# A change to a kernel

A Trainium2 kernel in Tile. Each change is traced through the code before it is run; then its result is given, and at the end why.

## The inputs

From the reference program:

~~~python
kernel_name = 'mk_decoder_postln_d2_seqx_r8_e9dd71'
~~~

The reference program's inputs, by name, type and shape:

~~~text
x: float32 [4, 256, 256]
ctx_1024: float32 [4, 256, 128]
fside_BxSx2_0: float32 [4, 256, 2]
L0_attn_Wq: float32 [256, 1024]
L0_attn_Wk: float32 [256, 1024]
L0_attn_Wv: float32 [256, 2048]
L0_attn_Wg: float32 [256, 2048]
L0_attn_Ws: float32 [256, 1024]
L0_attn_Wo: float32 [2048, 256]
L0_attn_g_norm_weight: float32 [128]
L0_xattn_in_proj_w: float32 [256, 128]
L0_xattn_conv_w: float32 [256, 4]
L0_xattn_conv_b: float32 [256]
L0_xattn_x_proj_w: float32 [40, 256]
L0_xattn_dt_proj_w: float32 [256, 8]
L0_xattn_dt_proj_b: float32 [256]
L0_xattn_A_log: float32 [256, 16]
L0_xattn_D: float32 [256]
L0_ffn_w_router: float32 [64, 256]
L0_ffn_wg: float32 [64, 256, 176]
L0_ffn_wv: float32 [64, 256, 176]
L0_ffn_wo: float32 [64, 176, 256]
L0_ffn_swg: float32 [256, 176]
L0_ffn_swv: float32 [256, 176]
L0_ffn_swo: float32 [176, 256]
L1_attn_wq: float32 [256, 256]
L1_attn_bq: float32 [256]
L1_attn_wk: float32 [256, 256]
L1_attn_bk: float32 [256]
L1_attn_wv: float32 [256, 256]
L1_attn_bv: float32 [256]
L1_attn_wo: float32 [256, 256]
L1_attn_bo: float32 [256]
L1_xattn_Wq: float32 [256, 256]
L1_xattn_Wkv: float32 [128, 512]
L1_xattn_Wout: float32 [256, 256]
L1_xattn_bout: float32 [256]
L1_ffn_c_fc: float32 [256, 1024]
L1_ffn_c_proj: float32 [256, 1024]
~~~

## The kernel

This version passes the check below. Parts that the changes do not touch are left out, as marked.

~~~python
from contextlib import ExitStack
import numpy as np
import concourse.bass as bass
import concourse.tile as tile
from concourse import mybir
from concourse._compat import with_exitstack
F32 = mybir.dt.float32
AF = mybir.ActivationFunctionType
ALU = mybir.AluOpType
AX = mybir.AxisListType
PSUM = bass.MemoryType.PSUM
P = 128
B, S, D = 4, 256, 256
NT = B * S // P
KD = D // P
EPS = 1e-5
MAGIC = 12582912.0
DX = D + 8
C_ID, C_MASK, C_BLK, C_IND, C_EXP, C_END = 0, 128, 512, 640, 648, 777
def constants():
    c = np.zeros((P, C_END), np.float32)
    i = np.arange(P)
    tri = (i[:, None] <= i[None, :]).astype(np.float32)
    c[:, C_ID:C_ID + P] = np.eye(P, dtype=np.float32)
    c[:, C_MASK:C_MASK + 128] = tri
    c[:, C_MASK + 128:C_MASK + 256] = 1.0
    c[:, C_MASK + 256:C_MASK + 384] = tri
    c[:, C_BLK:C_BLK + P] = i[:, None] // 16 == i[None, :] // 16
    c[:, C_IND:C_IND + 8] = i[:, None] // 16 == np.arange(8)[None, :]
    c[:, C_EXP:C_EXP + 64] = np.arange(64)
    c[:, C_EXP + 64:C_EXP + 128] = np.arange(64) * P
    c[:, C_EXP + 128] = i
    return c
class Net:
    def __init__(self, ctx, tc, a, out):
        self.tc, self.nc, self.a, self.out = tc, tc.nc, a, out
        nc = self.nc
        self.cpool = ctx.enter_context(tc.tile_pool(name="const", bufs=1))
# ... lines 39 to 67 stand in the diff
            self.nc.vector.tensor_copy(out, in_)
        else:
            self.nc.scalar.copy(out, in_)
    def mm(self, out, pairs):
        n = len(pairs)
        for i, (l, r) in enumerate(pairs):
            self.nc.tensor.matmul(out, lhsT=l, rhs=r, start=i == 0, stop=i == n - 1)
    def layernorm(self, ts, res):
        mv = self.ln_moments(res)
        self.ln_apply(ts, res, mv, self.ln_root(mv, len(ts)))
    def ln_moments(self, res):
        st = self.small.tile([P, 8, 6], F32, name="ln_st")
        mv = self.small.tile([P, 8, 2], F32, name="ln_mv")
        for i, r in enumerate(res):
            self.nc.vector.bn_stats(st[:, i, :], r)
            self.nc.vector.bn_aggr(mv[:, i, :], st[:, i, :])
        return mv
    def ln_root(self, mv, n):
        rs = self.small.tile([P, 8], F32, name="ln_rs")
        self.nc.scalar.activation(rs[:, :n], mv[:, :n, 1], AF.Sqrt, bias=self.eps)
        return rs
    def ln_apply(self, ts, res, mv, rs):
        n = len(ts)
        self.nc.vector.reciprocal(rs[:, :n], rs[:, :n])
        for i, t in enumerate(ts):
            self.nc.vector.tensor_scalar(
                self.x[t], res[i], mv[:, i, 0:1], rs[:, i:i + 1], ALU.subtract, ALU.mult
            )
    def transpose_x(self, b, pool, tag):
        nc = self.nc
        ps = pool.tile([P, KD, 2, P], F32, tag=tag, name=f"xtp{b}")
        for k in range(KD):
# ... lines 100 to 110 stand in the diff
        self.nc.sync.dma_start(out=t, in_=src.partition_broadcast(P))
        return t
    def l0_attn(self):
        nc, tc, a = self.nc, self.tc, self.a
        DK, DV, M, HH = 64, 128, 64, 8
        NS, DC, DR = 16, 4, 8
        NR, N2 = DR + 2 * NS, 2 * S
        tok = [slice(t * P, (t + 1) * P) for t in range(2)]
        with ExitStack() as ctx:
            wp = ctx.enter_context(tc.tile_pool(name="w0", bufs=1))
            p1 = ctx.enter_context(tc.tile_pool(name="a1", bufs=1))
            p2 = ctx.enter_context(tc.tile_pool(name="a2", bufs=2))
# ... lines 123 to 128 stand in the diff
                for n in names:
                    src, cols = a["L0_attn_W" + n], {"s": 512, "q": 512, "k": 512, "v": 1024, "g": 1024}.get(n)
# ... lines 131 to 140 stand in the diff
            def bank(name, shape=(512,)):
                return ps_g.tile([P, *shape], F32, tag="g", name=name)
            def slots(b, w, E, t):
# ... lines 144 to 164 stand in the diff
                    for z in range(2):
                        r = slice(z * 64, z * 64 + 64)
                        self.mm(ps[z][:, cs], [(lT[r, j, i], rT[r, j, t])])
                sb = [p2.tile([P, 384], F32, name="at", bufs=6) for _ in range(2)]
                for z in range(2):
                    nc.vector.tensor_mul(sb[z], ps[z], self.mask)
                return sb
            def over_i(out0, out1, m, rhs):
                self.mm(out0, [(m[:, 0:128], rhs(0))])
# ... lines 174 to 183 stand in the diff
                    nc.scalar.copy(xp[:, :, DC - 1:], ps)
                    acc = du[hf][c].rearrange("p (b s) -> p b s", s=S)
# ... lines 186 to 221 stand in the diff
                    st["bcs"][q] = bc
# ... lines 223 to 229 stand in the diff
                    row(q)
                    dA = pw.tile([P, N2], F32, name="dA", bufs=6)
                    nc.scalar.activation(dA, delta[hf][c], AF.Exp, scale=Am[:, c, n:n + 1])
                    if c == 0:
                        st["hs"][q] = pw.tile([P, 2, N2], F32, name="h", bufs=5)
                    nc.gpsimd.tensor_mul(st["hs"][q][:, c, :], du[hf][c], st["bcs"][q][:, 0, :])
                    nc.gpsimd.memset(dA.rearrange("p (b s) -> p b s", s=S)[:, :, 0:1], 0.0)
                    st["dAs"][i] = dA
                    st["given"] += 1
            def sums(lag):
                while len(st["sums"]) > lag:
                    hf, h = st["sums"].pop(0)
                    nc.gpsimd.dma_start(out=yssm[hf], in_=h, accum_op=ALU.add)
            def take(k):
                for _ in range(k):
                    i = st["done"]
                    if i == st["given"]:
                        return
                    hf, n, c = order[i]
                    q = i // 2
                    h = st["hs"][q][:, c, :]
                    nc.vector.tensor_tensor_scan(h, st["dAs"][i], h, 0.0, ALU.mult, ALU.add)
                    nc.vector.tensor_mul(h, h, st["bcs"][q][:, 1, :])
                    st["done"] += 1
                    if c:
                        st["sums"].append((hf, st["hs"][q]))
                        sums(1 if q + 1 < 2 * NS else 0)
                        row(q + 3)
            def gate_silu(b):
                gs = []
                for c in range(2):
                    g = p2.tile([P, S], F32, name="gz")
                    nc.scalar.activation(g, self.x[2 * b + c], AF.Silu)
                    gs.append(g)
                return gs
            def gate_mul(b, gs):
                assert st["done"] >= 2 * NS * (b // 2 + 1) + 2 * (b < 2)
                for c in range(2):
                    y = yssm[b // 2][:, c, b % 2 * S:b % 2 * S + S]
                    nc.vector.tensor_mul(y, y, gs[c])
            def gate_turn(b):
                ps = bank("yT", (2, D))
                for t in range(2):
                    for c in range(2):
                        l0 = b % 2 * S + t * P
                        nc.tensor.transpose(ps[:, t, c * P:(c + 1) * P], yssm[b // 2][:, c, l0:l0 + P], self.ident)
                res = []
                for t in range(2):
                    r = p2.tile([P, D], F32, tag="gz", name="res_s")
                    nc.vector.tensor_add(r, self.x[2 * b + t], ps[:, t, :])
                    res.append(r)
                return res, self.ln_moments(res)
            def gate_end(b, res, mv, rs):
                self.ln_apply([2 * b, 2 * b + 1], res, mv, rs)
                ps = bank("xtp", (KD, 2, P))
                for k in range(KD):
                    for j in range(2):
# ... lines 287 to 327 stand in the diff
                    es.append(e)
                ET = p1.tile([P, 4, S], F32, name="ET")
                for j in range(0, 4, 2):
                    ps = bank("et", (2, 2, P))
                    for i in range(2):
                        for t in range(2):
                            nc.tensor.transpose(ps[:, i, t, :], E[:, t, (j + i) * P:(j + i + 1) * P], self.ident)
                    nc.scalar.copy(ET[:, j:j + 2, :].rearrange("p j s -> p (j s)"), ps.rearrange("p i t s -> p (i t s)"))
                for t in range(2):
                    m = self.small.tile([P, HH], F32, name="mx")
                    nc.vector.tensor_reduce(m, es[t], AX.X, ALU.max)
                    nc.vector.tensor_sub(es[t], es[t], m.unsqueeze(2).to_broadcast([P, HH, M]))
                v, gs = (p1.tile([P, 2, HH * DV], F32, name=nm) for nm in ("v", "gs"))
                def values(t, c):
                    ps = bank("vg")
                    self.mm(ps, [(self.xT[b][:, k, tok[t]], w["v"][:, k, c * 512:c * 512 + 512]) for k in range(KD)])
                    nc.scalar.copy(v[:, t, c * 512:(c + 1) * 512], ps)
                def gates(t, c):
# ... lines 346 to 376 stand in the diff
                wts = [causal(ET, rT, j) for j in range(2)]
                def read(j):
                    for z in range(2):
                        h = 2 * j + z
# ... lines 381 to 432 stand in the diff
                        for i in range(4):
                            nc.tensor.transpose(ps[:, i, :], gs[:, t, (j + i) * DV:(j + i + 1) * DV], self.ident)
                        dst = ogT[:, j:j + 4, tok[t]]
                        if j:
                            nc.vector.tensor_scalar(dst, ps, gnw, None, ALU.mult)
                        else:
# ... lines 439 to 446 stand in the diff
                    self.mm(ps, [(ogT[:, h, tok[t]], w["o"][:, h, :]) for h in range(HH)])
                    r = p2.tile([P, D], F32, name="res") if hf else self.x[2 * b + t]
                    nc.vector.tensor_add(r, self.x[2 * b + t], ps)
                    res.append(r)
                gated = None
                if hf:
# ... lines 453 to 461 stand in the diff
    def l0_ffn(self, wpool):
        nc, tc, a = self.nc, self.tc, self.a
        NE, K, F, G = 64, 6, 176, 4
        FH = F // 2
        NOV, MAXOV = 4, self.MAXOV
        U32 = mybir.dt.uint32
        with ExitStack() as ctx:
            p1 = ctx.enter_context(tc.tile_pool(name="m1", bufs=1))
            p2 = ctx.enter_context(tc.tile_pool(name="m2", bufs=2))
            p3 = ctx.enter_context(tc.tile_pool(name="m3", bufs=3))
            pg = ctx.enter_context(tc.tile_pool(name="mg", bufs=2))
            ps_g = ctx.enter_context(tc.tile_pool(name="m_g", bufs=2, space=PSUM))
            ps_t = ctx.enter_context(tc.tile_pool(name="m_t", bufs=2, space=PSUM))
            ps_o = ctx.enter_context(tc.tile_pool(name="m_o", bufs=2, space=PSUM))
            wr, swg, swv, swo = (self.w[n] for n in ("wr", "swg", "swv", "swo"))
            xs, ys = self.xs, self.ys
# ... lines 478 to 480 left out
            def over_tiles(v):
                return v.unsqueeze(1).to_broadcast([P, NT, NE])
            xp = p1.tile([P, NT, DX], F32, name="xp")
            for t in range(NT):
                nc.scalar.copy(
                    xp[:, t, 0:D].rearrange("p (k j) -> p k j", k=KD), self.x[t].rearrange("p (j k) -> p k j", k=KD)
                )
                nc.gpsimd.tensor_scalar(xp[:, t, D + 6:DX], iota_p.to_broadcast([P, 2]), float(t * P), 6.0, ALU.add, ALU.mult)
            own = p1.tile([P, NE + NOV], F32, name="own")
            nc.gpsimd.tensor_scalar(own[:, 0:NE], e_base, iota_p, 1.0, ALU.add, ALU.add)
            nc.gpsimd.tensor_scalar(own[:, NE:], e_base[:, 0:NOV], own[:, NE - 1:NE], float(P), ALU.add, ALU.add)
            sc, cw, eq, pre, key = (p1.tile([P, NT, NE], F32, name=n) for n in ("sc", "cw", "eq", "pre", "key"))
            sel = p1.tile([P, NT + 1, NE], F32, name="sel")
            selc = p1.tile([P, NT + 1, NE], F32, name="selc")
            ps = ps_t.tile([P, NT, NE], F32, tag="t", name="lg")
            for t in range(NT):
                sl = slice((t % 2) * P, (t % 2) * P + P)
                self.mm(ps[:, t, :], [(self.xT[t // 2][:, k, sl], wr[:, k, :]) for k in range(KD)])
            mx = self.small.tile([P, NT], F32, name="rmx")
            nc.vector.tensor_reduce(mx, ps, AX.X, ALU.max)
            nc.vector.tensor_sub(sc, ps, mx.unsqueeze(2).to_broadcast([P, NT, NE]))
            nc.scalar.activation(sc, sc, AF.Exp)
            nc.vector.tensor_reduce(mx, sc, AX.X, ALU.add)
            nc.vector.reciprocal(mx, mx)
            nc.vector.tensor_mul(sc, sc, mx.unsqueeze(2).to_broadcast([P, NT, NE]))
            m8 = self.small.tile([P, NT, 8], F32, name="m8")
            for t in range(NT):
                nc.vector.max(m8[:, t, :], sc[:, t, :])
            s = sel[:, 0:NT, :]
            last = m8[:, :, K - 1:K].to_broadcast([P, NT, NE])
            nc.vector.tensor_tensor(s, sc, last, ALU.is_gt)
            nc.vector.tensor_tensor(eq, sc, last, ALU.is_equal)
            nc.vector.tensor_reduce(mx, s, AX.X, ALU.add)
# ... lines 514 to 524 left out
            n_e, more, upto, past = (p1.tile([P, NE], F32, name=n) for n in ("n_e", "more", "upto", "past"))
# ... lines 526 to 559 left out
                at = p2.tile([P, 2], U32, name="at")
# ... lines 561 to 568 left out
            def give(y, xg, key):
                n = xg.shape[1]
                f = p2.tile([P, G, K], F32, name="cmp")
                r = p2.tile([P, G], F32, name="cmp_n")
                to = p3.tile([P, G], U32, name="to")
                nc.vector.tensor_tensor(f[:, 0:n], xg[:, :, D:D + K], key.unsqueeze(2).to_broadcast([P, n, K]), ALU.is_gt)
                nc.vector.tensor_reduce(r[:, 0:n], f[:, 0:n], AX.X, ALU.add)
                nc.vector.tensor_tensor(to[:, 0:n], r[:, 0:n], xg[:, :, D + 6], ALU.add)
                for i in range(n):
                    put = nc.gpsimd.indirect_dma_start(
                        out=ys, out_offset=bass.IndirectOffsetOnAxis(ap=to[:, i:i + 1], axis=0),
                        in_=y[:, i, :], in_offset=None, bounds_check=B * S * K - 1, oob_is_err=False,
                    )
                    for other in back:
                        tc.declare_no_dep(put.ins, other.ins, reason="rows of their own")
                    back.append(put)
# ... lines 585 to 598 left out
            def experts(xg, ws):
# ... lines 600 to 604 left out
                xT = p3.tile([P, 2, KD, P], F32, name="xgT")
# ... lines 606 to 637 left out
            for g in range(NE // G):
                es = slice(g * G, (g + 1) * G)
# ... lines 640 to 653 left out
            def beyond(i):
# ... lines 655 to 663 left out
                if i < NOV:
                    key = own[:, NE + i:NE + i + 1]
                else:
                    key = p2.tile([P, 1], F32, name="key_o")
# ... lines 668 to 697 left out
    def l1_attn(self):
        nc, tc, a = self.nc, self.tc, self.a
        with ExitStack() as ctx:
            p1 = ctx.enter_context(tc.tile_pool(name="l1", bufs=1))
            p2 = ctx.enter_context(tc.tile_pool(name="l2", bufs=2))
# ... lines 703 to 713 left out
            for b in range(B):
                xT = self.xT[b]
# ... lines 716 to 764 left out
    def project(self, o, w, bias, t, pool, ps, tag):
        nc = self.nc
        pt = ps.tile([P, 2, P], F32, tag=tag, name="prt")
        for c in range(2):
            nc.tensor.transpose(pt[:, c, :], o[:, c * P:(c + 1) * P], self.ident)
        oT = pool.tile([P, 2, P], F32, name="oT")
        self.evac(oT, pt)
        pp = ps.tile([P, D], F32, tag=tag, name="prp")
        self.mm(pp, [(oT[:, c, :], w[:, c, :]) for c in range(2)])
        r = pool.tile([P, D], F32, name="res_p", bufs=4)
        nc.gpsimd.tensor_add(r, self.x[t], bias)
        nc.vector.tensor_add(r, r, pp)
        return r
    def l1_xattn(self):
        nc, tc, a = self.nc, self.tc, self.a
        H, HD, HP = 32, 8, 32
        SCALE = float(np.float32(1.0) / np.sqrt(np.float32(HD)))
        TWO_PI_HI, TWO_PI_LO = 6.28125, float(2 * np.pi - 6.28125)
        with ExitStack() as ctx:
            p1 = ctx.enter_context(tc.tile_pool(name="c1", bufs=1))
            p2 = ctx.enter_context(tc.tile_pool(name="c2", bufs=2))
            p3 = ctx.enter_context(tc.tile_pool(name="c3", bufs=3))
            ps_q = ctx.enter_context(tc.tile_pool(name="c_q", bufs=4, space=PSUM))
            ps_k = ctx.enter_context(tc.tile_pool(name="c_k", bufs=3, space=PSUM))
            ps_v = ctx.enter_context(tc.tile_pool(name="c_v", bufs=1, space=PSUM))
            wq, wkv, wo, bo, ctxT, pos = (self.w[n] for n in ("wq2", "wkv2", "wo2", "bo2", "ctxT", "pos"))
            ctxT = ctxT[:, 0, :]
# ... lines 792 to 815 left out
            def rope(src, t, pad):
                raw = p3.tile([P, H, 4, 2], F32, name="raw")
                nc.scalar.copy(raw.rearrange("p h f i -> p (h f i)"), src)
                dst = pad[:, :, 0:HD].rearrange("p h (f i) -> p h f i", i=2)
# ... lines 820 to 828 left out
            def bank(name, shape):
                return ps_q.tile([P, *shape], F32, tag="q", name=name)
            def turned(dst, pad, g):
                pt = bank("pt", (2, 2, P))
# ... lines 833 to 839 left out
            def prepare(b):
                kT, qT = (p3.tile([P, 8, S], F32, name=n) for n in ("kT2", "qT2"))
# ... lines 842 to 855 left out
                mx = p3.tile([P, 2, H], F32, name="mx2")
                return kT, v, qT, mx
            def logits(u, up, s):
                ws = [None] * 4
                for i in range(0, 4, 2):
                    now = []
                    if u:
                        kT, _, qT, _ = u
                        for j in (i, i + 1):
                            now.append((ps_k.tile([P, 2, S], F32, tag="k", name="lgk"), kT, qT, j))
                    if up:
                        kT, _, qT, _ = up
# ... lines 868 to 881 left out
            def place(u):
                _, _, qT, mx = u
                pt = bank("pm", (2, P))
# ... lines 885 to 900 left out
            def output(b, oT):
                res = []
                for t in range(2):
                    o = p2.tile([P, H, HD], F32, name="o2")
                    rs = p3.tile([P, H], F32, name="rs2")
                    for q in range(2):
                        pt = bank("pto", (16, HP))
# ... lines 908 to 912 left out
                        hs = slice(16 * q, 16 * q + 16)
# ... lines 914 to 918 left out
            us = [prepare(0), prepare(1)]
# ... lines 920 to 923 left out
            last, po = None, None
            for b in range(B):
                oT = p1.tile([P, 8, S], F32, name="oT2")
                for s in range(8):
                    steps = logits(us[b], us[b + 1] if b + 1 < B else None, s)
                    if last:
                        u, bl, sl, wl, oTl = last
                        if sl % 2 == 0:
                            po = ps_v.tile([P, 2, S], F32, name="po2")
# ... lines 933 to 952 left out
    def l1_ffn(self):
        nc, tc = self.nc, self.tc
        w1, w2 = self.w["cfc"], self.w["cpj"]
        NH = 1024
        with ExitStack() as ctx:
            p2 = ctx.enter_context(tc.tile_pool(name="f2", bufs=2))
            ps_h = ctx.enter_context(tc.tile_pool(name="f_h", bufs=2, space=PSUM))
            ps_t = ctx.enter_context(tc.tile_pool(name="f_t", bufs=2, space=PSUM))
            ps_o = ctx.enter_context(tc.tile_pool(name="f_o", bufs=2, space=PSUM))
            for b in range(B):
                res = []
                for i in range(2):
                    t = 2 * b + i
                    ph = ps_h.tile([P, NH], F32, name="ph")
                    for n in range(2):
                        sl = slice(n * 512, n * 512 + 512)
                        self.mm(ph[:, sl], [(self.xT[b][:, k, i * P:(i + 1) * P], w1[:, k, sl]) for k in range(KD)])
                    h = p2.tile([P, NH], F32, name="hr")
# ... lines 971 to 975 left out
                    nc.vector.tensor_scalar(xm, xm, EPS, None, ALU.max)
                    nc.vector.reciprocal(iv, xm)
                    nc.vector.tensor_scalar(h, h, iv, 255.0, ALU.mult, ALU.mult)
                    nc.vector.tensor_scalar(h, h, MAGIC, MAGIC, ALU.add, ALU.subtract)
                    nc.vector.tensor_scalar(xm, xm, 1.0 / 255.0, None, ALU.mult)
                    hT = p2.tile([P, NH // P, P], F32, name="hT")
                    for q in range(0, NH // P, 4):
                        pt = ps_t.tile([P, 4, P], F32, name="fpt")
                        for j in range(4):
                            nc.tensor.transpose(pt[:, j, :], h[:, (q + j) * P:(q + j + 1) * P], self.ident)
                        self.evac(hT[:, q:q + 4, :], pt)
                    po = ps_o.tile([P, D], F32, name="fpo")
                    self.mm(po, [(hT[:, j, :], w2[:, j, :]) for j in range(NH // P)])
                    r = p2.tile([P, D], F32, name="res_f", bufs=4)
                    nc.vector.scalar_tensor_tensor(r, po, xm, self.x[t], ALU.mult, ALU.add)
                    res.append(r)
# ... lines 992 to 995 left out
    def ternary(self, w, ps_o):
        nc = self.nc
        wf = w.rearrange("p k m -> p (k m)")
        sc = self.small.tile([P, 1], F32, name="tsc")
        iv = self.small.tile([P, 1], F32, name="tiv")
        nc.vector.tensor_reduce(sc, wf, AX.X, ALU.add, apply_absolute_value=True)
        ps = ps_o.tile([P, D], F32, tag="o", name="po")
        self.mm(ps[:, 0:1], [(self.ones, sc)])
        nc.vector.tensor_scalar(sc, ps[:, 0:1], 1.0 / (P * wf.shape[1]), EPS, ALU.mult, ALU.max)
        nc.vector.reciprocal(iv, sc)
# ... lines 1006 to 1029 stand in the diff
            ("wr", "L0_ffn_w_routerT"), ("swg", "L0_ffn_swg"), ("swv", "L0_ffn_swv"),
            ("wq1", "L1_attn_wqT"), ("wk1", "L1_attn_wkT"), ("wv1", "L1_attn_wvT"), ("wo1", "L1_attn_woT"),
            ("wq2", "L1_xattn_Wq"), ("wkv2", "L1_xattn_Wkv"), ("wo2", "L1_xattn_Wout"),
            ("cfc", "L1_ffn_c_fc"), ("cpj", "L1_ffn_c_projT"),
        ):
            w[name] = self.load(p, name, a[key])
        n = a["L0_ffn_swo"].shape[0] // 2
        w["swo"] = p.tile([n, 2, D], F32, name="swo")
        nc.sync.dma_start(out=w["swo"], in_=a["L0_ffn_swo"].rearrange("(p f) d -> p f d", p=n))
        for name, key in (("bk1", "L1_attn_bk"), ("bv1", "L1_attn_bv"), ("bo1", "L1_attn_bo"), ("bo2", "L1_xattn_bout")):
            w[name] = self.load_row(p, name, a[key])
        w["bq1"] = p.tile([P, 2], F32, name="bq1")
        nc.sync.dma_start(out=w["bq1"], in_=a["L1_attn_bq"].rearrange("(c p) -> p c", p=P))
        w["pos"] = p.tile([P, NT, 2], F32, name="pos")
        nc.sync.dma_start(out=w["pos"], in_=a["fside_BxSx2_0"].rearrange("(t p) c -> p t c", p=P))
    def run(self):
        tc = self.tc
        self.l0_attn()
        with tc.tile_pool(name="w_l1", bufs=1) as w1p:
            self.load_rest(w1p)
            with tc.tile_pool(name="w_moe", bufs=2) as wm:
# ... lines 1051 to 1057 left out
def layout(inputs):
    a = {k: np.asarray(v) for k, v in inputs.items()}
    d = {}
    x = a.pop("x").reshape(B * S, D)
    d["x"], d["xT"] = x, x.T
    d["ctxT"] = a.pop("ctx_1024").reshape(B * S, 128).T
    d["fside_BxSx2_0"] = a.pop("fside_BxSx2_0").reshape(B * S, 2)
# ... lines 1065 to 1069 left out
    d.update(a)
    d["consts"] = constants()
    return {k: np.ascontiguousarray(v) for k, v in d.items()}
def kernel(**inputs):
# ... lines 1074 to 1080 left out
    out = nc.dram_tensor("out_0", (B * S, D), F32, kind="ExternalOutput").ap()
# ... lines 1082 to 1085 left out
~~~

## The check

Each version is built for the chip and then run in the instruction-level simulator with its race detector on. The run must end, and the outputs must be finite and agree with the reference within bounds. A version can fail by a data race, a semaphore race, a deadlock, NaN or inf, wrong values, a read of memory that it has not written, or a refusal by the build. The simulator fills memory that was never written with NaN and refuses most reads of bytes that still belong to an earlier tile. Tile gives a tile its slot at its first write; tiles of one tag take their slots in the order in which the code first writes them, while other ready work may be reordered; a deadlock over slots is found when the kernel is built. The race detector takes semaphore waits and drains, with what follows from them, as order. Queue order serves between TensorE's matmuls and transposes, except in the row-tile case below; on another engine it does not order a compute instruction's write after an earlier compute instruction's read, whatever the distance. It also counts as data races, when nothing orders them, two engines on one PSUM bank and 32-partition quadrant, reads included; two matmuls from different row tiles of one tiling mode into one bank and quadrant; and two Pool instructions in which different Q7 cores both read or both write the same 16 partitions, the cores being counted from each operand's start partition. A wait on an engine's compute instruction covers its earlier compute instructions. Most reads of SBUF or PSUM bytes last written under another tensor's name are refused, padding included.

## Change 1, to the kernel above

~~~diff
--- before.py
+++ after.py
@@ -39,29 +39,25 @@
         self.xpool = ctx.enter_context(tc.tile_pool(name="xp", bufs=1))
         self.small = ctx.enter_context(tc.tile_pool(name="small", bufs=4))
         self.c = self.cpool.tile([P, C_END], F32, name="c")
-        nc.sync.dma_start(out=self.c, in_=a["consts"])
         self.ident = self.c[:, C_ID:C_ID + P]
         self.mask = self.c[:, C_MASK:C_MASK + 384]
         self.tri = self.c[:, C_MASK:C_MASK + 128]
         self.ones = self.c[:, C_MASK + 128:C_MASK + 256]
         self.eps = self.cpool.tile([P, 1], F32, name="eps")
         nc.gpsimd.memset(self.eps, EPS)
-        self.x, self.xT = [], []
-        xT = a["xT"].rearrange("(k p) t -> p k t", p=P)
-        for b in range(B):
-            t = self.xpool.tile([P, KD, S], F32, name=f"xT{b}")
-            nc.sync.dma_start(out=t, in_=xT[:, :, b * S:(b + 1) * S])
-            self.xT.append(t)
-        for t in range(NT):
-            xt = self.xpool.tile([P, D], F32, name=f"x{t}")
-            nc.scalar.dma_start(out=xt, in_=a["x"][t * P:(t + 1) * P, :])
-            self.x.append(xt)
+        self.xT = [self.xpool.tile([P, KD, S], F32, name=f"xT{b}") for b in range(B)]
+        self.x = [self.xpool.tile([P, D], F32, name=f"x{t}") for t in range(NT)]
         self.turn, self.w = 0, {}
         dram = ctx.enter_context(tc.tile_pool(name="dram", bufs=1, space=bass.MemoryType.DRAM))
         self.MAXOV = B * S * 6 // P - 1
         self.bc = [dram.tile([32, 2 * S], F32, name=f"bc{hf}") for hf in range(2)]
         self.xs = dram.tile([(64 + self.MAXOV) * P, DX], F32, name="xs")
         self.ys = dram.tile([B * S * 6, D], F32, name="ys")
+    def load_xT(self, b):
+        src = self.a["xT"].rearrange("(k p) t -> p k t", p=P)
+        self.nc.sync.dma_start(out=self.xT[b], in_=src[:, :, b * S:(b + 1) * S])
+    def load_x(self, t):
+        self.nc.scalar.dma_start(out=self.x[t], in_=self.a["x"][t * P:(t + 1) * P, :])
     def evac(self, out, in_):
         self.turn += 1
         if self.turn % 2:
@@ -100,11 +96,11 @@
             for j in range(2):
                 nc.tensor.transpose(ps[:, k, j, :], self.x[2 * b + j][:, k * P:(k + 1) * P], self.ident)
         self.evac(self.xT[b].rearrange("p k s -> p (k s)"), ps.rearrange("p k j s -> p (k j s)"))
-    def load(self, pool, name, src):
+    def load(self, pool, name, src, queue=None):
         n, m = src.shape
         k = n // P
         t = pool.tile([P, k, m], F32, name=name)
-        self.nc.sync.dma_start(out=t, in_=src.rearrange("(k p) m -> p k m", p=P))
+        (queue or self.nc.sync).dma_start(out=t, in_=src.rearrange("(k p) m -> p k m", p=P))
         return t
     def load_row(self, pool, name, src):
         t = pool.tile([P, src.shape[0]], F32, name=name)
@@ -123,6 +119,7 @@
             ps_g = ctx.enter_context(tc.tile_pool(name="a_g", bufs=2, space=PSUM))
             ps_a = ctx.enter_context(tc.tile_pool(name="a_a", bufs=4, space=PSUM))
             ps_k = ctx.enter_context(tc.tile_pool(name="a_k", bufs=1, space=PSUM))
+            pw = ctx.enter_context(tc.tile_pool(name="s_w", bufs=1))
             ctx.enter_context(tc.manual_schedule())
             def load_half(hf, names=("s", "q", "k", "v", "g", "o")):
                 w = {}
@@ -131,10 +128,22 @@
                     src = src[:, hf * cols:(hf + 1) * cols] if cols else src[hf * 1024:(hf + 1) * 1024, :]
                     w[n] = self.load(wp, f"w{n}0", src)
                 return w
+            self.load_xT(0)
+            w = load_half(0, ("s",))
+            nc.scalar.dma_start(out=self.c, in_=a["consts"])
             self.load_ssm()
-            w = load_half(0)
+            w.update(load_half(0, ("q", "k")))
+            self.load_xT(1)
+            w.update(load_half(0, ("v", "g")))
             gnw = wp.tile([P, 1], F32, name="gnw")
             nc.sync.dma_start(out=gnw, in_=a["L0_attn_g_norm_weight"].unsqueeze(1))
+            for t in range(2):
+                self.load_x(t)
+            w.update(load_half(0, ("o",)))
+            for b in range(2, B):
+                self.load_xT(b)
+            for t in range(2, NT):
+                self.load_x(t)
             names = ("inw", "ctxT", "xpw", "dtw", "convw", "convb", "dtb", "Am", "Dv")
             inw, ctxT, xpw, dtw, cw, cb, dtb, Am, Dv = (self.w[n] for n in names)
             ctxT = ctxT[:, 0, :]
@@ -144,21 +153,23 @@
                 ps = bank("s")
                 self.mm(ps, [(self.xT[b][:, k, tok[t]], w["s"][:, k, :]) for k in range(KD)])
                 nc.vector.tensor_scalar(E[:, t, :], ps, 32.0, -32.0, ALU.min, ALU.max)
-            def project(b, w, E):
+            def running(E):
+                rz = p1.tile([P, 2, 512], F32, name="rz")
+                for t in range(2):
+                    ps = bank("z")
+                    self.mm(ps, [(self.ones, E[:, i, :]) for i in range(t)] + [(self.tri, E[:, t, :])])
+                    nc.scalar.copy(rz[:, t, :], ps)
+                return rz
+            def project(b, w):
                 qT, kT = (p1.tile([P, 4, S], F32, name=n) for n in ("qT", "kT"))
-                for dst, wx, scale in ((qT, w["q"], DK ** -0.5), (kT, w["k"], 1.0)):
-                    for j in range(0, 4, 2):
+                for j in range(0, 4, 2):
+                    for dst, wx, scale in ((qT, w["q"], DK ** -0.5), (kT, w["k"], 1.0)):
                         ps = bank("qk", (2, S))
                         for i in range(2):
                             c0 = (j + i) * P
                             self.mm(ps[:, i, :], [(wx[:, k, c0:c0 + P], self.xT[b][:, k, :]) for k in range(KD)])
                         nc.scalar.activation(dst[:, j:j + 2, :], ps, AF.Copy, scale=scale)
-                rz = p1.tile([P, 2, 512], F32, name="rz")
-                for t in range(2):
-                    ps = bank("z")
-                    self.mm(ps, [(self.ones, E[:, i, :]) for i in range(t)] + [(self.tri, E[:, t, :])])
-                    nc.scalar.copy(rz[:, t, :], ps)
-                return qT, kT, rz
+                return qT, kT
             def causal(lT, rT, j):
                 ps = [ps_a.tile([P, 384], F32, tag="a", name="ps_at") for _ in range(2)]
                 for cs, i, t in ((slice(0, 256), slice(0, P), slice(0, S)), (slice(256, 384), slice(P, S), slice(P, S))):
@@ -174,10 +185,9 @@
                 self.mm(out1, [(m[:, 128:256], rhs(0)), (m[:, 256:384], rhs(1))])
             yssm = [p1.tile([P, 2, N2], F32, name=f"y{hf}") for hf in range(2)]
             delta, du = ([[p1.tile([P, N2], F32, name=f"{n}{hf}{c}") for c in range(2)] for hf in range(2)] for n in ("dl", "du"))
-            def conv(hf, pt):
-                us = []
+            def conv(hf):
                 for c in range(2):
-                    xp = pt.tile([P, 2, S + DC - 1], F32, name="xp_s", bufs=2)
+                    xp = pw.tile([P, 2, S + DC - 1], F32, tag="dA", name="xp_s", bufs=6)
                     nc.gpsimd.memset(xp[:, :, 0:DC - 1], 0.0)
                     ps = bank("xin", (2, S))
                     self.mm(ps, [(inw[:, 0, c * P:(c + 1) * P], ctxT[:, hf * N2:(hf + 1) * N2])])
@@ -186,36 +196,46 @@
                     nc.vector.tensor_scalar(acc, xp[:, :, 0:S], cw[:, c, 0:1], None, ALU.mult)
                     for j in range(1, DC):
                         nc.vector.scalar_tensor_tensor(acc, xp[:, :, j:j + S], cw[:, c, j:j + 1], acc, ALU.mult, ALU.add)
+            def conv_silu(hf):
                 for c in range(2):
-                    u = pt.tile([P, N2], F32, name=f"u{hf}{c}")
-                    nc.scalar.activation(u, du[hf][c], AF.Silu, bias=cb[:, c, :])
-                    us.append(u)
-                return us
-            def maps(hf, us, pt):
-                xd = pt.tile([NR, N2], F32, name=f"xd{hf}")
+                    nc.scalar.activation(yssm[hf][:, c, :], du[hf][c], AF.Silu, bias=cb[:, c, :])
+            def maps(hf):
+                xd = pw.tile([NR, N2], F32, tag="dA", name="xd", bufs=6)
                 ps = bank("xdp")
-                self.mm(ps[0:NR, :], [(xpw[:, c, :], us[c]) for c in range(2)])
+                self.mm(ps[0:NR, :], [(xpw[:, c, :], yssm[hf][:, c, :]) for c in range(2)])
                 nc.scalar.copy(xd, ps[0:NR, :])
                 nc.sync.dma_start(out=self.bc[hf], in_=xd[DR:NR, :])
-                ex, ln, rd = (pt.tile([P, 2, N2], F32, name=n) for n in ("ex", "ln", "rd"))
+                return xd
+            def maps_dt(hf, xd):
                 for c in range(2):
                     ps = bank("dtp")
                     self.mm(ps, [(dtw[:, c * P:(c + 1) * P], xd[0:DR, :])])
                     nc.vector.tensor_scalar(delta[hf][c], ps, dtb[:, c, :], 0.0, ALU.add, ALU.max)
-                    nc.scalar.activation(ex[:, c, :], ps, AF.Abs, bias=dtb[:, c, :])
-                nc.scalar.activation(ex, ex, AF.Exp, scale=-1.0)
-                nc.scalar.activation(ln, ex, AF.Ln, bias=1.0)
-                nc.vector.tensor_scalar(rd, ex, 1.0, 1.0, ALU.add, ALU.subtract)
-                nc.vector.tensor_sub(rd, ex, rd)
-                nc.vector.tensor_add(ln, ln, rd)
+                    nc.scalar.activation(du[hf][c], ps, AF.Abs, bias=dtb[:, c, :])
+            def steps_log(hf):
+                lns = []
                 for c in range(2):
-                    nc.vector.tensor_add(delta[hf][c], delta[hf][c], ln[:, c, :])
-                    nc.vector.tensor_mul(du[hf][c], delta[hf][c], us[c])
-                    nc.vector.tensor_scalar(yssm[hf][:, c, :], us[c], Dv[:, c, :], None, ALU.mult)
+                    nc.scalar.activation(du[hf][c], du[hf][c], AF.Exp, scale=-1.0)
+                for c in range(2):
+                    ln = pw.tile([P, N2], F32, tag="dA", name="ln", bufs=6)
+                    nc.scalar.activation(ln, du[hf][c], AF.Ln, bias=1.0)
+                    lns.append(ln)
+                return lns
+            def steps_of(hf, lns):
+                for c, ln in enumerate(lns):
+                    e, u, d = du[hf][c], yssm[hf][:, c, :], delta[hf][c]
+                    rd = pw.tile([P, N2], F32, tag="dA", name="rd", bufs=6)
+                    nc.vector.tensor_scalar(rd, e, 1.0, 1.0, ALU.add, ALU.subtract)
+                    nc.vector.tensor_sub(rd, e, rd)
+                    nc.vector.tensor_add(d, d, ln)
+                    nc.vector.tensor_add(d, d, rd)
+                    nc.vector.tensor_mul(e, d, u)
+                    nc.vector.tensor_scalar(u, u, Dv[:, c, :], None, ALU.mult)
+                st["halves"] = hf + 1
             order = [(hf, n, c) for hf in range(2) for n in range(NS) for c in range(2)]
-            st = dict(given=0, done=0, hs={}, bcs={}, dAs={}, sums=[])
+            st = dict(given=0, done=0, halves=0, hs={}, bcs={}, dAs={}, sums=[])
             def row(q):
-                if q < 2 * NS and q not in st["bcs"]:
+                if q < NS * st["halves"] and q not in st["bcs"]:
                     bc = pw.tile([P, 2, N2], F32, name="bc", bufs=3)
                     rows = self.bc[q // NS].rearrange("(k n) s -> n k s", k=2)[q % NS]
                     nc.sync.dma_start(out=bc, in_=rows.partition_broadcast(P))
@@ -223,7 +243,7 @@
             def give(k):
                 for _ in range(k):
                     i = st["given"]
-                    if i == len(order) or i - st["done"] == 6:
+                    if i == 2 * NS * st["halves"] or i - st["done"] == 6:
                         return
                     hf, n, c = order[i]
                     q = i // 2
@@ -287,41 +307,40 @@
                         nc.tensor.transpose(ps[:, k, j, :], self.x[2 * b + j][:, k * P:(k + 1) * P], self.ident)
                 nc.scalar.copy(self.xT[b].rearrange("p k s -> p (k s)"), ps.rearrange("p k j s -> p (k j s)"))
             units = [(hf, b) for hf in range(2) for b in range(B)]
-            with tc.tile_pool(name="s_t", bufs=1) as pt:
-                nc.scalar.activation(Am, Am, AF.Exp)
-                nc.vector.tensor_scalar(Am, Am, -1.0, None, ALU.mult)
-                us = [conv(hf, pt) for hf in range(2)]
-                E = p1.tile([P, 2, 512], F32, name="E")
-                for t in range(2):
-                    slots(0, w, E, t)
-                nc.scalar.activation(E, E, AF.Exp)
-                maps(0, us[0], pt)
-                ahead = (*project(0, w, E), E)
-                maps(1, us[1], pt)
-            pw = ctx.enter_context(tc.tile_pool(name="s_w", bufs=1))
-            for q in range(3):
-                row(q)
-            give(6)
-            self.clear_lists()
+            E = p1.tile([P, 2, 512], F32, name="E")
+            for t in range(2):
+                slots(0, w, E, t)
+            nc.scalar.activation(E, E, AF.Exp)
+            rz = running(E)
+            qT, kT = project(0, w)
+            conv(0)
+            nc.scalar.activation(Am, Am, AF.Exp)
+            nc.vector.tensor_scalar(Am, Am, -1.0, None, ALU.mult)
+            conv_silu(0)
+            ats = [causal(kT, qT, j) for j in range(2)]
+            xd = maps(0)
             gated = None
             for n, (hf, b) in enumerate(units):
-                qT, kT, rz, E = ahead
                 more = n + 1 < len(units)
+                if n + 1 == B:
+                    w1 = load_half(1, ("s", "q", "k"))
                 ok = [ps_k.tile([P, 512], F32, tag=f"k{t}", name="ok") for t in range(2)]
-                ats = [causal(kT, qT, j) for j in range(2)]
                 for j in range(HH // 2):
                     for z in range(2):
                         cs = slice((2 * j + z) * M, (2 * j + z) * M + M)
                         over_i(ok[0][:, cs], ok[1][:, cs], ats[j][z], lambda i: E[:, i, cs])
                     if j + 2 < HH // 2:
                         ats.append(causal(kT, qT, j + 2))
-                    if j == 0:
-                        nc.vector.reciprocal(rz[:, :, 0:256], rz[:, :, 0:256])
-                    if j == 1:
-                        nc.vector.reciprocal(rz[:, 0, 256:], rz[:, 0, 256:])
-                    take(1)
-                nc.vector.reciprocal(rz[:, 1, 256:], rz[:, 1, 256:])
-                es, mx = [], []
+                if n == 0:
+                    maps_dt(0, xd)
+                    lns = steps_log(0)
+                    for t in range(2):
+                        nc.vector.reciprocal(rz[:, t, :], rz[:, t, :])
+                if n == 2:
+                    xd = maps(1)
+                give(4)
+                take(1)
+                es = []
                 for t in range(2):
                     e = p2.tile([P, HH, M], F32, name="e")
                     nc.vector.tensor_mul(e.rearrange("p h m -> p (h m)"), ok[t], rz[:, t, :])
@@ -346,31 +365,45 @@
                     ps = bank("vg")
                     self.mm(ps, [(self.xT[b][:, k, tok[t]], w["g"][:, k, c * 512:c * 512 + 512]) for k in range(KD)])
                     nc.scalar.activation(gs[:, t, c * 512:(c + 1) * 512], ps, AF.Silu)
-                take(1)
                 values(0, 0)
                 values(0, 1)
+                if n == 2:
+                    maps_dt(1, xd)
+                    lns = steps_log(1)
                 for t in range(2):
                     nc.scalar.activation(es[t], es[t], AF.Exp)
+                if n == 0:
+                    steps_of(0, lns)
+                    for q in range(3):
+                        row(q)
+                else:
+                    take(2)
                 sm = self.small.tile([P, 2, HH], F32, name="sm")
                 for t in range(2):
                     nc.vector.tensor_reduce(sm[:, t, :], es[t], AX.X, ALU.add)
                     ef = es[t].rearrange("p h m -> p (h m)")
-                    nc.gpsimd.tensor_mul(ef, ef, rz[:, t, :])
-                nc.vector.tensor_mul(sm, sm, sm)
-                nc.vector.tensor_scalar(sm, sm, EPS * DV, None, ALU.mult)
+                    nc.vector.tensor_mul(ef, ef, rz[:, t, :])
                 values(1, 0)
                 values(1, 1)
-                give(3)
-                take(2)
+                if more:
+                    nb = units[n + 1][1]
+                    w_next = w if n + 1 != B else w1
+                    E = p1.tile([P, 2, 512], F32, name="E")
+                    for t in range(2):
+                        slots(nb, w_next, E, t)
+                    nc.scalar.activation(E, E, AF.Exp)
+                take(2 if n == 0 else 1)
+                nc.vector.scalar_tensor_tensor(sm, sm, EPS * DV, sm, ALU.mult, ALU.mult)
+                take(1 if 2 < n < 7 else 2)
                 rT = p1.tile([P, 4, S], F32, name="rT")
-                gates(0, 0)
-                for t in range(2):
-                    gates((1 + t) // 2, (1 + t) % 2)
+                for t in range(2):
                     ps = bank("rt", (4, P))
                     for j in range(4):
                         nc.tensor.transpose(ps[:, j, :], es[t].rearrange("p h m -> p (h m)")[:, j * P:(j + 1) * P], self.ident)
                     nc.scalar.copy(rT[:, :, tok[t]], ps)
-                gates(1, 1)
+                give(4)
+                for t in range(2):
+                    gates(t, 0)
                 if gated is not None:
                     gz = gate_silu(gated)
                 ms = self.small.tile([P, 2, HH], F32, name="ms")
@@ -381,52 +414,54 @@
                         over_i(po[0][:, h % 4, :], po[1][:, h % 4, :], wts[j][z], lambda i: v[:, i, h * DV:(h + 1) * DV])
                 def squares(q4):
                     cs = slice(q4 * 512, q4 * 512 + 512)
-                    sqs = []
-                    for t in range(2):
-                        sq = p2.tile([P, 4, DV], F32, name="sq")
-                        nc.scalar.activation(sq, po[t], AF.Square)
+                    sqs = [p2.tile([P, 4, DV], F32, name="sq") for t in range(2)]
+                    def gate(t):
                         nc.vector.tensor_mul(gs[:, t, cs], po[t].rearrange("p h d -> p (h d)"), gs[:, t, cs])
-                        sqs.append(sq)
+                    nc.scalar.activation(sqs[0], po[0], AF.Square)
+                    gate(1)
+                    nc.scalar.activation(sqs[1], po[1], AF.Square)
+                    gate(0)
                     return lambda: [
                         nc.vector.tensor_reduce(ms[:, t, q4 * 4:q4 * 4 + 4], sqs[t], AX.X, ALU.add) for t in range(2)
                     ]
                 po = [ps_k.tile([P, 4, DV], F32, tag=f"k{t}", name="po") for t in range(2)]
-                if gated is not None:
-                    gate_mul(gated, gz)
                 read(0)
                 wts.append(causal(ET, rT, 2))
                 read(1)
                 wts.append(causal(ET, rT, 3))
+                gates(0, 1)
                 first = squares(0)
-                if more:
-                    w_next = w if hf == units[n + 1][0] else load_half(1, ("s", "q", "k"))
-                    E = p1.tile([P, 2, 512], F32, name="E")
-                    slots(units[n + 1][1], w_next, E, 0)
-                first()
+                if gated is not None:
+                    gate_mul(gated, gz)
+                gates(1, 1)
                 po = [ps_k.tile([P, 4, DV], F32, tag=f"k{t}", name="po") for t in range(2)]
                 read(2)
+                first()
+                if 2 < n < 7:
+                    take(1)
                 if more:
-                    slots(units[n + 1][1], w_next, E, 1)
-                    nc.scalar.activation(E, E, AF.Exp)
-                    give(4)
+                    rz = running(E)
                 read(3)
                 squares(1)()
+                nc.vector.tensor_add(ms, ms, sm)
                 if gated is not None:
                     res_g, mv_g = gate_turn(gated)
-                nc.vector.tensor_add(ms, ms, sm)
-                take(1)
-                if more:
-                    ahead = (*project(units[n + 1][1], w_next, E), E)
+                if n + 1 == B:
+                    w_next.update(load_half(1, ("v", "g")))
                 nc.scalar.activation(ms, ms, AF.Sqrt, scale=1.0 / DV)
                 if gated is not None:
                     rs_g = self.ln_root(mv_g, 2)
+                if more:
+                    qT, kT = project(nb, w_next)
                 nc.vector.reciprocal(ms, ms)
                 for t in range(2):
                     o3 = gs[:, t, :].rearrange("p (h d) -> p h d", d=DV)
                     eng = nc.gpsimd if t else nc.vector
                     eng.tensor_mul(o3, o3, ms[:, t, :].unsqueeze(2).to_broadcast([P, HH, DV]))
+                if more:
+                    for t in range(2):
+                        nc.vector.reciprocal(rz[:, t, :], rz[:, t, :])
                 ogT = p1.tile([P, HH, S], F32, name="ogT")
-                take(1)
                 for t in range(2):
                     for j in range(0, HH, 4):
                         ps = bank("ot", (4, P))
@@ -439,8 +474,15 @@
                             nc.scalar.activation(dst, ps, AF.Copy, scale=gnw)
                 if gated is not None:
                     gate_end(gated, res_g, mv_g, rs_g)
-                give(6)
-                take(1)
+                if more:
+                    ats = [causal(kT, qT, j) for j in range(2)]
+                if n == 1:
+                    conv(1)
+                    conv_silu(1)
+                give(5)
+                take(3 if n else 4)
+                if n == 2:
+                    steps_of(1, lns)
                 res = []
                 for t in range(2):
                     ps = bank("po_", (D,))
@@ -453,9 +495,12 @@
                     mv = self.ln_moments(res)
                     self.ln_apply([2 * b, 2 * b + 1], res, mv, self.ln_root(mv, 2))
                     gated = b
-                if more and hf != units[n + 1][0]:
-                    w_next.update(load_half(1, ("v", "g", "o")))
+                if n + 1 == B:
+                    w_next.update(load_half(1, ("o",)))
+                if more:
                     w = w_next
+                    self.clear_lists(n, 7)
+            assert st["done"] == len(order)
             gate_mul(gated, gate_silu(gated))
             res_g, mv_g = gate_turn(gated)
             gate_end(gated, res_g, mv_g, self.ln_root(mv_g, 2))
@@ -1006,24 +1051,28 @@
         nc.vector.tensor_scalar(wf, wf, iv, MAGIC, ALU.mult, ALU.add)
         nc.vector.tensor_scalar(wf, wf, MAGIC, 1.0, ALU.subtract, ALU.min)
         nc.vector.tensor_scalar(wf, wf, -1.0, sc, ALU.max, ALU.mult)
-    def clear_lists(self):
-        none = self.xpool.tile([P, DX], F32, name="none")
-        self.nc.gpsimd.memset(none, 0.0)
-        self.nc.gpsimd.memset(none[:, D + 6:D + 7], float(8 * B * S))
-        for e in range(0, 64 + self.MAXOV, 4):
+    def clear_lists(self, part, parts):
+        if part == 0:
+            self.none = self.xpool.tile([P, DX], F32, name="none")
+            self.nc.gpsimd.memset(self.none, 0.0)
+            self.nc.gpsimd.memset(self.none[:, D + 6:D + 7], float(8 * B * S))
+        for e in range(4 * part, 64 + self.MAXOV, 4 * parts):
             n = min(4, 64 + self.MAXOV - e)
             self.nc.sync.dma_start(
-                out=self.xs.rearrange("(e p) d -> p e d", p=P)[:, e:e + n, :], in_=none.unsqueeze(1).to_broadcast([P, n, DX])
+                out=self.xs.rearrange("(e p) d -> p e d", p=P)[:, e:e + n, :],
+                in_=self.none.unsqueeze(1).to_broadcast([P, n, DX]),
             )
     def load_ssm(self):
         a, nc, w, p = self.a, self.nc, self.w, self.cpool
-        for name, key in (("inw", "in_proj_wT"), ("xpw", "x_proj_wT"), ("convw", "conv_w"), ("Am", "A_log")):
-            w[name] = self.load(p, name, a["L0_xattn_" + key])
+        w["ctxT"] = p.tile([P, 1, B * S], F32, name="ctxT")
+        nc.scalar.dma_start(out=w["ctxT"][:, 0, 0:2 * S], in_=a["ctxT"][:, 0:2 * S])
+        for name, key in (("inw", "in_proj_wT"), ("convw", "conv_w"), ("xpw", "x_proj_wT"), ("Am", "A_log")):
+            w[name] = self.load(p, name, a["L0_xattn_" + key], nc.scalar)
         for name, key in (("convb", "conv_b"), ("dtb", "dt_proj_b"), ("Dv", "D")):
-            w[name] = self.load(p, name, a["L0_xattn_" + key].unsqueeze(1))
+            w[name] = self.load(p, name, a["L0_xattn_" + key].unsqueeze(1), nc.scalar)
         w["dtw"] = p.tile(list(a["L0_xattn_dt_proj_wT"].shape), F32, name="dtw")
-        nc.sync.dma_start(out=w["dtw"], in_=a["L0_xattn_dt_proj_wT"])
-        w["ctxT"] = self.load(p, "ctxT", a["ctxT"])
+        nc.scalar.dma_start(out=w["dtw"], in_=a["L0_xattn_dt_proj_wT"])
+        nc.scalar.dma_start(out=w["ctxT"][:, 0, 2 * S:], in_=a["ctxT"][:, 2 * S:])
     def load_rest(self, p):
         a, nc, w = self.a, self.nc, self.w
         for name, key in (
~~~

### Trace

1. The diff in order.
 - Setup: the `c`, `xT{b}` and `x{t}` tiles stay; their DMAs move into `l0_attn`, into `load_xT` and `load_x`.
 - `load` gains a queue argument.
 - Pool `s_w` (`pw`) opens at the start; pool `s_t` goes.
 - `project` splits; `running` writes `rz`.
 - `conv`, `maps`, `steps_log` and `steps_of` put `xp_s`, `xd`, `ln` and `rd` on tag `dA` (6 slots); `u` lives in `yssm` and `ex` in `du`.
 - `row` and `give` are limited by `st["halves"]`.
 - Unit loop: new places and counts for `give`/`take`, `gates`, `squares`, next `E`/`rz`/`qT`/`ats`, and the half-1 weight loads.
 - `clear_lists(part, parts)` is split over units.
 - `load_ssm` goes to the scalar queue, with `ctxT` in two DMAs.

2. Loads. `self.c`, `xT0`, `ws`, `wq` and `wk` are all DMA-written before the first `slots` and `project`. `ctxT` columns 0:512 come from the first DMA and 512:1024 from the second; `conv(hf)` reads `hf * N2:(hf + 1) * N2`, so both ranges have a writer under the same name. `x[t]` is loaded for t 0 to 7 before any residual add. Tile orders each read behind its DMA. Closed.

3. Does the schedule finish 64 scan steps and satisfy `gate_mul`'s assert? `order` has 2*16*2 = 64 entries. (given, done) at the end of each unit:
 - n=0: the first `give(4)` stops at 0 because halves=0; after `steps_of(0)` the later calls give 6, and `take(4)` makes done 4.
 - n=1: give to 10; takes 1+2+1+2 reach 10; give to 14, then 16; `take(3)`: (16,13).
 - n=2: give to 19; done 19; give 23, 25; (25,22).
 - n=3: 28; done 27; give 32; done 28; 34; (34,31).
 - n=4: (43,40). n=5: (52,49). n=6: (61,58).
 - n=7: give 64; takes 1+2+1+2 give done 64.
 `gate_mul(0)` in n=5 needs 34 and sees 45; `gate_mul(1)` sees 54; `gate_mul(2)` in n=7 needs 64 and sees 64, as the second take is 2 there. The last sum is flushed by `sums(0)` at q=31. Both asserts hold.

4. Can the six `dA` slots deadlock? The rule is allocation from a free pool, first writes in code order.
 - Prologue: xp, xp, xd, ln, ln, rd fill six; the second rd finds xp freed.
 - n=1: outstanding 10 to 13 plus two xp make six; dA14 and dA15 follow once `conv(1)` has read its xp. The readers precede them in the code.
 - n=2 start: 13, 14, 15 and xd make four; dA16 and dA17 make six; dA18 must wait for scan 13. That scan is the next `take(1)` on VectorE. It needs only dA13, its h and its bc, all given. ScalarE stalls at dA18 and VectorE frees it.

5. Continuing n=2. After done=14 the live tiles are 14 to 18 and xd. `maps_dt(1)` is xd's last reader on TensorE (its DMA to `bc[1]` was queued before), so ln0 gets that slot. ln1 needs scan 14, in the later `take(2)`. Does VectorE need a ScalarE result behind ln1 before that scan? Its instructions in between are the `es` multiplies, max reduces and subtractions and the `tensor_scalar` on the `dtp` banks, none of which needs a ScalarE result behind ln1; the `es` Exp is consumed only after `take(2)`. No cycle.

 At the end: done 19, two ln plus dA19 to dA22 are six; dA23 and dA24 of `give(5)` wait for scans 19 and 20, which follow at once in `take(3)`. Then 22 to 24, two ln and rd0 are six; rd1 gets a slot that the c=0 adds on VectorE free. Closed.

6. `bc` has three slots. With odd done=2k+1 and i=done+5, `row(k+3)` needs the slot of q=k, whose c=1 step is not yet taken. Cases: n=2 with done 13 (row 9), n=2 with done 19 (row 12), n=4 with done 31 (row 18) and done 37 (row 21), and similarly later. In each the `take` is directly after the `give`, and its scan needs neither the stalled SyncE DMA nor the stalled Pool multiply. `h` with five slots: giving k+3 needs k-2, whose accumulate DMA was already issued with lag 1. Closed.

7. Aliased values. `conv` leaves its sum in `du`; `conv_silu` writes u into `yssm`; `maps_dt` overwrites `du` with Abs only afterwards. `steps_log` makes e = exp(-|z|) and ln(1+e). `steps_of` computes rd = e-((e+1)-1), adds ln and rd to delta, writes `du` = delta*u, and only then scales u by Dv. Every old use of u is before the scaling. The adds are associated differently, a rounding matter. The `scalar_tensor_tensor` on `sm` gives sm*(EPS*DV)*sm, as before. `row` for half 1 waits for halves=2, and `bc[1]` was written in `maps(1)`.

8. Moved reads in the unit. The new `E` (one slot) is written after `values(1, 1)`; the old one's readers, `over_i`, `running` and the ET transposes, stand earlier. The new `rz` follows both `ef` multiplies. `project` follows the last `causal(kT, qT, …)`. `at` has six slots: four carried `ats`, then j=2 after the first pair's use and j=3 after the second's.

 `squares(0)` needs `gates(0,0)` and `gates(1,0)`; both are issued. `squares(1)` needs `gates(0,1)` and `gates(1,1)`, also issued. `sq` has two slots and `first()` reads them before `squares(1)`. `gate(1)` and Square on `po[0]` use different banks, tags k0 and k1; the crossed pair is ordered by Tile's bank tracking.

9. Weights. At n=3 the half-1 s, q, k DMAs follow the last half-0 reads, made during n=2. v and g load after all `values` and `gates`; o after the `po_` matmuls. `w1` is a separate dict, so n=3 still indexes half 0's tiles for v, g and o.

10. `clear_lists`: 64+47 = 111 blocks, starts 0, 4, …, 108; seven parts at stride 28 cover all 28 starts, the last with n=3. `none` is filled in part 0.

11. Space and legality. `xp_s` is 2*259*4 = 2072 bytes, so a `dA` slot grows to 2080 and `s_w` by 192 bytes. The removed `s_t` was smaller than `s_w`, which followed it in the same space. The full total cannot be formed. The `ef` multiply on VectorE is SBUF only; Pool reads no PSUM.

12. Weighing. The riskiest new accesses are ln1 and dA23 on a full `dA` tag in n=2; they close on the `take(2)` and `take(3)` lines, which need nothing behind the stall. No race, unwritten read or wrong value follows from the printed lines. The forecast is a pass; the remainder is unseen space and builder slot behaviour.

Verdict before the run: it passes the check (chance of passing: 77 in 100).

### Result

The version passed the check. It also gave the right result on a Trainium2 chip.

## Why change 1 passed

A near version deadlocked:

~~~text
DeadlockException: Deadlock detected!
Tile bc_1373 (needed by I-1374, InstDMACopy from kernel.py::241) is waiting for a slot of tag 'bc' (without tag= or offset=, a tile's tag is its name) of pool 's_w' (bufs=3); all of that tag's slots are held by bc_1072, bc_1217, bc_1247.
Tile dA_1279 (needed by I-1280, InstActivation from kernel.py::252) is waiting for a slot of tag 'dA' (without tag= or offset=, a tile's tag is its name) of pool 's_w' (bufs=6); all of that tag's slots are held by dA_1159, dA_1265, dA_1270, dA_1274, ln_1208, ln_1210.
[cut]
~~~

From that version to this one:

~~~diff
--- before.py
+++ after.py
@@ -395,5 +395,5 @@
                 take(2 if n == 0 else 1)
                 nc.vector.scalar_tensor_tensor(sm, sm, EPS * DV, sm, ALU.mult, ALU.mult)
-                take(1)
+                take(1 if 2 < n < 7 else 2)
                 rT = p1.tile([P, 4, S], F32, name="rT")
                 for t in range(2):
@@ -438,5 +438,6 @@
                 read(2)
                 first()
-                take(1)
+                if 2 < n < 7:
+                    take(1)
                 if more:
                     rz = running(E)
~~~

The tightest place is unit `n == 2`, where tag `dA` (six slots) also holds two `ln` tiles until `steps_of(1, lns)`. In the passing version the takes up to `rT` bring `done` from 13 to 19 with `given` at 19. The `give(4)` after `rT` then needs steps 19 to 22: four `dA` plus two `ln`, exactly six. `take(1 if 2 < n < 7 else 2)` keeps that sum.

The near version had `take(1)` there, and its `take(1)` after `first()` ran in every unit. That one already took a step in unit 0, so `n == 2` began at (17,14), and before the `give(4)` after `rT` it stood at `given` 20 and `done` 19. The same `give(4)` needed steps 19 to 23, five `dA` beside two `ln`. The message shows this: `dA_1279` waits while four `dA` tiles, `ln_1208` and `ln_1210` hold the tag.

Step 19's scan was the `take(1)` after `first()`. Ahead of it on VectorE stand `gate(1)`, which needs the Silu of `gates`, and `first()`, which needs the Square outputs. Both ScalarE results are issued behind the stalled Exp. The cycle assumes queues in code order, as `manual_schedule()` suggests. `bc_1373` is likely row 12, waiting for step 19 and so a consequence.

The limit is the printed `bufs=6`, confirmed by the message. From `n == 3` no `ln` is live, so the later take is safe.

The trace in hindsight. The forecast was right. Steps 3 to 5 decided it: (19,19), then `give` to 23, and "two ln plus dA19 to dA22 are six" all recount correctly. Step 12 named ln1 and dA23 as riskiest; the near run shows the last `dA` of the earlier `give(4)`, whose count the trace has but which it never tied to the preceding take of 2. The result settles the slot behaviour and the space total, which step 11 could not form. The `n < 7` bound has its own use, which step 3 saw: with one take there, `done` would be 63 at `gate_mul(2)`, short of the asserted 64 (not run separately; the near version's message shows only the deadlock).

To carry over. When temporaries join the tag of a pipelined tile, count live slots at every allocation while they live; where the tag overflows, check that the releasing instruction has nothing ahead of it on its engine that needs work queued behind the stalled allocation.
